# A change to a kernel

A Trainium2 kernel in Tile for eight cores. Each change is traced through the code before it is run; then its result is given, and at the end why.

## The inputs

From the reference program:

~~~python
kernel_name = 'mk_xattn_ffn_d1_seqx_r2_eda8ad'
~~~

The reference program's inputs, by name, type and shape, before any split over the cores:

~~~text
x: bfloat16 [2, 2048, 512]
ctx_1024: bfloat16 [2, 77, 512]
L0_xattn_Wq: bfloat16 [512, 512]
L0_xattn_Wk: bfloat16 [512, 512]
L0_xattn_Wv: bfloat16 [512, 512]
L0_xattn_Wp: bfloat16 [512, 512]
L0_xattn_bp: bfloat16 [512]
L0_xattn_lq1: bfloat16 [16]
L0_xattn_lk1: bfloat16 [16]
L0_xattn_lq2: bfloat16 [16]
L0_xattn_lk2: bfloat16 [16]
L0_xattn_subln_w: bfloat16 [32]
L0_ffn_gate_w: bfloat16 [8, 512]
L0_ffn_w_gate: bfloat16 [8, 2048, 512]
L0_ffn_w_up: bfloat16 [8, 2048, 512]
L0_ffn_w_down: bfloat16 [8, 512, 2048]
~~~

## The kernel

This version passes the check below. Parts that the changes do not touch are left out, as marked.

~~~python
import contextlib
import itertools
import math
import concourse.bass as bass
from concourse.libnrt import PhysicalAddress, get_dma_mask_from_physical, logical_to_physical_core_id
from concourse import mybir
from concourse.kernels.custom_comms.mesh import (
    tile_mesh_allgather_device,
    tile_mesh_alltoall_device,
)
F32 = mybir.dt.float32
BF = mybir.dt.bfloat16
I32 = mybir.dt.int32
I16 = mybir.dt.int16
ALU = mybir.AluOpType
ACTF = mybir.ActivationFunctionType
AX = mybir.AxisListType
PE, DVE, ACTE, POOL, SPE = (getattr(mybir.EngineType, n) for n in ("PE", "DVE", "Activation", "Pool", "SP"))
GROUPS = [list(range(8))]
LAM_INIT = 0.8 - 0.6 * math.exp(-0.3 * 4)
EPS = 1e-5
C8 = ("core_a", "core_b", "hbm")
def input_shard_spec():
    return {
        "x": (None, C8, None),
        "L0_ffn_w_gate": (C8, None, None),
        "L0_ffn_w_up": (C8, None, None),
        "L0_ffn_w_down": (C8, None, None),
    }
def kernel(tc, ins, outs):
    nc = tc.nc
    out = outs[0]
    with (
        tc.sbuf_pool(name="const", bufs=1) as cp,
        tc.sbuf_pool(name="work", bufs=2) as wp,
        tc.sbuf_pool(name="one", bufs=1) as op,
        tc.psum_pool(name="psum", bufs=3) as pp,
    ):
        Kernel(tc, nc, ins, out, cp, wp, op, pp).run()
class Side:
    def __init__(self, *gens):
        self.gens = list(gens)
    def step(self, n=1):
        while n > 0 and self.gens:
            try:
                next(self.gens[0])
                n -= 1
            except StopIteration:
                self.gens.pop(0)
    def drain(self):
        self.step(1 << 30)
def drive(main, side, rate):
    acc = 0.0
    for own in main:
        acc += rate if own is None else own
        n = int(acc)
        acc -= n
        side.step(n)
COLS = (((0, 256), (256, 256)), ((0, 256), (256, 128), (384, 128)))
class Kernel:
    def __init__(self, tc, nc, ins, out, cp, wp, op, pp):
        self.tc, self.nc, self.ins, self.out = tc, nc, ins, out
        self.cp, self.wp, self.op, self.pp = cp, wp, op, pp
    def big(self, dt=F32, n=1024, name="big"):
        return self.pp.tile([128, n], dt, tag="big", bufs=2, name=name)
    def sm(self, dt=F32, name="sm"):
        return self.pp.tile([128, 512], dt, tag="sm", bufs=1, name=name)
    def py(self, dt=F32, name="py"):
        return self.pp.tile([128, 512], dt, tag="py", bufs=1, name=name)
    def rt(self, n=512, dt=F32, name="rt"):
        return self.pp.tile([128, n], dt, tag="rt", bufs=2, name=name)
    def run(self):
# ... lines 73 to 81 left out
            self.start(prep)
        o = self.att_o(0)
        self.emit(prep, self.att_qt_g(1))
        for _ in range(3):
            next(o)
        q = self.att_q(1)
        for _ in range(3):
            next(q)
        with self.tc.issue_after(self.squared):
            self.emit(q)
        for _ in range(3):
            next(o)
        m = self.att_s(1)
        with self.tc.issue_after(self.scaled):
            for _ in range(2):
                next(m)
        self.emit(o)
        n = len(self.nc.cur_bb.bb.instructions)
        self.exchange(0)
        for i in self.nc.cur_bb.bb.instructions[n:]:
            if i.engine == POOL:
                self.tc.add_manual_dep(i, self.keyed.name, mybir.DependencyInfo(
                    mybir.DependencyClass.NoSync, mybir.DependencyReason.DATA), reason="issue order")
        with self.tc.issue_after(self.mid):
            for _ in range(2):
                next(m)
        with self.tc.issue_after(self.split):
            self.emit(m)
        r = self.route(0)
        next(r)
        next(r)
        next(r)
        with self.tc.issue_after(self.count):
            self.emit(self.values(1))
        self.emit(r)
        with self.tc.issue_after(self.valid), self.tc.issue_after(self.signs):
            self.emit(self.att_m_g(1))
        m = self.att_exp(1)
        next(m)
        with self.tc.issue_after(self.ranks):
            for _ in range(3):
                next(m)
        with self.tc.issue_after(self.slots):
            self.emit(m)
        with self.tc.issue_after(self.exped):
            self.nc.scalar.preload_act_table_set("silu_and_others")
        o, f = self.att_o(1), self.ffn(0)
        next(o)
        next(o)
        self.gather_dma(0)
        with self.tc.issue_after(self.fetch):
            self.clear()
        next(f)
        next(f)
        self.emit(o, self.exchange_g(1), self.route(1))
        self.gather_dma(1)
        for _ in range(18):
            next(f)
        for k in range(4):
            with self.tc.issue_after(self.down):
                self.gather(1, (k,))
            next(f)
        self.emit(f)
        f, c = self.ffn(1), itertools.chain(self.combine(0), self.combine(1))
        next(f)
        for _ in range(10):
            next(f)
            next(c)
        self.emit(c, f)
    def emit(self, *gens):
        for g in gens:
            for _ in g:
                pass
    def start(self, prep):
        self.spare = self.rt
        self.consts()
        self.maxima()
        self.warm(10)
        self.emit(self.att_ln(0))
        self.nc.scalar.activation(out=self.gc[:], in_=self.gw[:], func=ACTF.Copy, accum_out=self.gs[:])
        self.selector(1)
        self.ctx_t()
        self.warm(3)
        self.att_qt(0)
        self.front()
        c = self.consts_route()
        next(prep)
        next(c)
        next(prep)
        self.emit(c, self.values(0))
        next(self.exp0)
        next(self.exp0)
        ln = self.att_ln(1)
        self.emit(ln, self.exp0, self.keys_g(1))
    def att_m_g(self, b):
        self.att_m(b)
        yield
    def front(self):
        q, m, k0, k1 = self.att_q(0), self.att_s(0), self.keys_g(0, (0,)), self.keys_g(0, (1,))
        next(k0)
        next(q)
        self.emit(k0)
        next(q)
        next(m)
        self.emit(k1)
        for _ in range(3):
            next(q)
            next(m)
        next(q)
        self.att_m_half(0, 0)
        next(m)
        next(m)
        self.exp0 = self.att_exp(0)
        next(self.exp0)
        next(self.exp0)
        self.att_m_half(0, 1)
    def selector(self, b):
        (self.nc.vector if b == 0 else self.nc.gpsimd).tensor_scalar(
            out=self.kaug[b][96:128, :, :, :].rearrange("p c h k -> p (c h) k")[:, 0:32, :],
            in0=self.ident[96:128, 96:128].unsqueeze(2).broadcast_to([32, 32, 77]),
            scalar1=-1.0, scalar2=None, op0=ALU.mult)
    def ln1_alt(self, b):
        nc, wp, x = self.nc, self.wp, self.xs[b]
        xn = self.xn[b] = wp.tile([128, 2, 512], BF, name="xn")
        sm = wp.tile([128, 2, 2], F32, name="lasm", bufs=1)
        for j in range(2):
            nc.scalar.activation(out=xn[:, j, :], in_=x[:, j, :], func=ACTF.Copy, accum_out=sm[:, 0, j:j + 1])
            yield
        for j in range(2):
            nc.scalar.activation(out=xn[:, j, :], in_=x[:, j, :], func=ACTF.Square, accum_out=sm[:, 1, j:j + 1])
            yield
        nc.gpsimd.tensor_scalar(out=sm[:], in0=sm[:], scalar1=1.0 / 512, scalar2=None, op0=ALU.mult)
        m2 = wp.tile([128, 2], F32, name="lam2", bufs=1)
        nc.gpsimd.tensor_tensor(out=m2[:], in0=sm[:, 0, :], in1=sm[:, 0, :], op=ALU.mult)
        nc.gpsimd.tensor_tensor(out=m2[:], in0=sm[:, 1, :], in1=m2[:], op=ALU.subtract)
        nc.gpsimd.tensor_scalar(out=m2[:], in0=m2[:], scalar1=0.0, scalar2=None, op0=ALU.max)
        yield
        yield
        rs = wp.tile([128, 2], F32, name="lnrs")
        nc.scalar.activation(out=rs[:], in_=m2[:], func=ACTF.Ln, bias=self.epst[:, 0:1])
        nc.scalar.activation(out=rs[:], in_=rs[:], func=ACTF.Exp, scale=-0.5)
        nb = wp.tile([128, 2], F32, name="lanb", bufs=1)
        nc.gpsimd.tensor_tensor(out=nb[:], in0=sm[:, 0, :], in1=rs[:], op=ALU.mult)
        nc.gpsimd.tensor_scalar(out=nb[:], in0=nb[:], scalar1=-1.0, scalar2=None, op0=ALU.mult)
        yield
        yield
        for j in range(2):
            nc.scalar.activation(out=xn[:, j, :], in_=x[:, j, :], func=ACTF.Identity, scale=rs[:, j:j + 1], bias=nb[:, j:j + 1])
            yield
    def warm(self, n, into=None, after=None):
        nc = self.nc
        ps = self.rt() if into is None else into
        for i in range(n):
            if i == 0 and after is not None:
                nc.tensor.matmul(ps[:, 0:after.shape[-1]], lhsT=self.zero[:, 0:128], rhs=after, start=True, stop=True)
            else:
                nc.tensor.matmul(ps[:], lhsT=self.zero[:, 0:128], rhs=self.zero[:], start=True, stop=True)
    def load(self):
        nc, cp, ins = self.nc, self.cp, self.ins
        self.xs = [cp.tile([128, 2, 512], BF, name=f"x{b}") for b in range(2)]
        self.ctx = cp.tile([77, 2, 512], BF, name="ctx")
        wall = self.op.tile([128, 4, 4, 512], BF, name="wall", tag="b16", bufs=3)
        self.wt = {n: wall[:, i, :, :] for i, n in enumerate(["Wq", "Wk", "Wv", "Wp"])}
        def ldx(b):
            nc.sync.dma_start(out=self.xs[b][:], in_=ins["x"][b, :, :].rearrange("(p j) d -> p j d", j=2))
        def ldw(n):
            nc.sync.dma_start_transpose(out=self.wt[n], in_=ins["L0_xattn_" + n][:, :])
        nc.scalar.dma_start(out=self.ctx[:], in_=ins["ctx_1024"].rearrange("b k d -> k b d"))
        self.gw = cp.tile([8, 512], BF, name="gw")
        self.gs = cp.tile([8, 1], F32, name="gs")
        self.gc = self.op.tile([8, 512], F32, name="gc", tag="abc")
        nc.scalar.dma_start(out=self.gw[:], in_=ins["L0_ffn_gate_w"][:, :])
        ldx(0)
        ldw("Wk")
        ldw("Wq")
        ldx(1)
        ldw("Wv")
        self.bp = cp.tile([1, 512], BF, name="bp")
        nc.sync.dma_start(out=self.bp[:], in_=ins["L0_xattn_bp"][:].unsqueeze(0))
        self.lv = cp.tile([1, 4, 16], BF, name="lv")
        for i, n in enumerate(["lq1", "lk1", "lq2", "lk2"]):
            nc.sync.dma_start(out=self.lv[:, i, :], in_=ins["L0_xattn_" + n][:].unsqueeze(0))
        self.sub = cp.tile([1, 32], BF, name="sub")
        nc.sync.dma_start(out=self.sub[:], in_=ins["L0_xattn_subln_w"][:].unsqueeze(0))
        ldw("Wp")
        self.wg = cp.tile([128, 4, 2048], BF, name="wg")
        self.wu = cp.tile([128, 4, 2048], BF, name="wu")
        self.wd = cp.tile([128, 16, 512], BF, name="wd")
# ... lines 270 to 272 left out
        self.agd = [nc.dram_tensor(f"agd{b}", [1024, 1024], BF) for b in range(2)]
        self.dense = [[nc.dram_tensor(f"dense{b}{h}", [2048, w], BF) for h, (_, w) in enumerate(COLS[b])] for b in range(2)]
        self.zero = cp.tile([128, 512], BF, name="zero")
    def consts(self):
        nc, cp = self.nc, self.cp
        nc.vector.memset(self.zero[:], 0.0)
        self.epst = cp.tile([128, 1], F32, name="epst")
        nc.vector.memset(self.epst[:], EPS)
        idf = cp.tile([128, 128], BF, name="idf")
        nc.gpsimd.memset(idf[:], 0.0)
# ... lines 283 to 285 left out
        self.maskk = cp.tile([96, 6], BF, name="maskk")
# ... lines 287 to 291 left out
        self.onesf = cp.tile([1, 128], F32, name="onesf")
        nc.gpsimd.memset(self.onesf[:], 1.0)
        self.vaug = {}
        for b in range(2):
            self.vaug[b] = cp.tile([77, 16, 33], BF, name=f"vaug{b}")
            nc.gpsimd.memset(self.vaug[b][:, :, 32:33], 1.0)
        self.ones = cp.tile([128, 128], BF, name="ones")
        nc.gpsimd.memset(self.ones[:], 1.0)
        self.kaug, self.qaug = [], []
        for b in range(2):
            q = [cp.tile([128, 3, 256], BF, name=f"qaug{b}{h}") for h in range(2)]
            nc.gpsimd.memset(q[1][0:96, 2, :], 0.0)
            self.qaug.append(q)
            k = cp.tile([128, 6, 6, 77], BF, name=f"kaug{b}")
# ... lines 306 to 308 left out
    def maxima(self):
        nc, cp = self.nc, self.cp
        self.mxs = [[cp.tile([128, 2, 32], BF, name=f"mx0{h}") for h in range(2)], [cp.tile([128, 2, 32], BF, name="mx1")] * 2]
        for mx in self.mxs[0]:
            nc.gpsimd.memset(mx[:], 0.0)
    def consts_route(self):
        nc, cp = self.nc, self.cp
        gc = self.gc
        self.ghl = self.op.tile([8, 2, 512], BF, name="ghl", tag="junk")
# ... lines 318 to 322 left out
        self.ones1 = cp.tile([128, 128], BF, name="ones1")
        nc.gpsimd.memset(self.ones1[:], 1.0)
        nc.gpsimd.memset(self.ones1[0:1, :], 0.0)
        self.tri = cp.tile([128, 128], BF, name="tri")
# ... lines 327 to 329 left out
        self.iotap = cp.tile([128, 1], F32, name="iotap")
        nc.gpsimd.iota(self.iotap[:], pattern=[[0, 1]], base=0, channel_multiplier=1,
                       allow_small_or_imprecise_dtypes=True)
        self.iota1 = cp.tile([128, 64], BF, name="iota1")
        nc.gpsimd.iota(self.iota1[:], pattern=[[1, 64]], base=1, channel_multiplier=0,
                       allow_small_or_imprecise_dtypes=True)
        self.k64 = cp.tile([128, 9], F32, name="k64")
        nc.gpsimd.iota(self.k64[:], pattern=[[64, 9]], base=0, channel_multiplier=0,
                       allow_small_or_imprecise_dtypes=True)
        self.mult = cp.tile([128, 3], F32, name="mult")
# ... lines 340 to 342 left out
        for b in range(2):
            v = cp.tile([128, 16, 5], BF, name=f"v5{b}")
# ... lines 345 to 350 left out
    def prep(self):
        nc, cp = self.nc, self.cp
        lp = cp.tile([1, 2, 16], F32, name="lp")
        for i in range(2):
            nc.gpsimd.tensor_tensor(out=lp[:, i, :], in0=self.lv[:, 2 * i, :], in1=self.lv[:, 2 * i + 1, :], op=ALU.mult)
        ls = cp.tile([1, 2], F32, name="ls")
        nc.vector.tensor_reduce(out=ls[:], in_=lp[:], axis=AX.X, op=ALU.add)
        nc.scalar.activation(out=ls[:], in_=ls[:], func=ACTF.Exp)
        onesf = self.onesf
        subr = cp.tile([1, 4, 32], F32, name="subr")
        nc.gpsimd.tensor_scalar(out=subr[:], in0=self.sub[:].unsqueeze(1).broadcast_to([1, 4, 32]),
                                scalar1=1.0 - LAM_INIT, scalar2=None, op0=ALU.mult)
        yield
        nl = cp.tile([1, 1], F32, name="nl")
        nc.gpsimd.tensor_tensor(out=nl[:], in0=ls[:, 1:2], in1=ls[:, 0:1], op=ALU.subtract)
        nc.gpsimd.tensor_scalar(out=nl[:], in0=nl[:], scalar1=-LAM_INIT, scalar2=None, op0=ALU.add)
        yield
        ps = self.sm()
        nc.tensor.matmul(ps[:, 0:1], lhsT=onesf[:], rhs=nl[:], start=True, stop=True)
        nc.tensor.matmul(ps[:, 1:2], lhsT=subr[:].rearrange("a b c -> a (b c)"), rhs=onesf[:, 0:1], start=True, stop=True,
                         skip_group_check=True)
        ns = cp.tile([128, 2], F32, name="ns")
        yield
        nc.vector.tensor_copy(out=ns[:], in_=ps[:, 0:2])
        self.neglam, self.subs = ns[:, 0:1], ns[:, 1:2]
        yield
    def gate_t(self):
        nc = self.nc
        pg = self.big(dt=BF, n=512)
        for d in range(4):
            for i in range(2):
                o = (d * 2 + i) * 8
                nc.tensor.transpose(pg[:, o:o + 8], self.ghl[:, i, d * 128:(d + 1) * 128], self.ident[0:8, 0:8])
        self.gwt = self.cp.tile([128, 8, 8], BF, name="gwt")
        nc.vector.tensor_copy(out=self.gwt[:].rearrange("p a b -> p (a b)"), in_=pg[:, 0:64])
    def ctx_t(self):
        nc, cp = self.nc, self.cp
        ctxt = self.ctxt = cp.tile([128, 4, 2, 77], BF, name="ctxt")
        for b in range(2):
            ps = self.ab(0, BF)
            for d in range(4):
                nc.tensor.transpose(ps[:, d * 80:d * 80 + 77], self.ctx[:, b, d * 128:(d + 1) * 128],
                                    self.ident[0:77, 0:77])
            nc.scalar.copy(out=ctxt[:, :, b, :], in_=ps[:, 0:320].rearrange("p (d k) -> p d k", d=4)[:, :, 0:77])
    def keys(self, b):
        for _ in self.keys_g(b):
            pass
    def keys_g(self, b, gs=(0, 1)):
        nc = self.nc
        for g in gs:
            ps = self.rt()
            w = 128
            for i in range(3):
                c = 3 * g + i
                rows = 96 if c < 5 else 32
                for d in range(4):
                    nc.tensor.matmul(ps[0:rows, i * w:i * w + 77], lhsT=self.wt["Wk"][:, d, c * 96:c * 96 + rows],
                                     rhs=self.ctxt[:, d, b, :], start=d == 0, stop=d == 3, skip_group_check=True)
            pool = g or b
            if pool:
                ks = self.wp.tile([96, 3, 77], BF, name="ks")
                v = ps[:, 0:3 * w].rearrange("p (c k) -> p c k", c=3)[:, :, 0:77]
                for r, cs in ((96, slice(0, 2)), (32, slice(2, 3))) if g else ((96, slice(0, 3)),):
                    nc.scalar.copy(out=ks[0:r, cs, :], in_=v[0:r, cs, :])
            yield
            for i in range(3):
                c = 3 * g + i
                nh = 6 if c < 5 else 2
                rows = nh * 16
                src = ks[0:rows, i, :] if pool else ps[0:rows, i * w:i * w + 77]
                key = (nc.gpsimd if pool else nc.vector).tensor_tensor(
                    out=self.kaug[b][0:rows, c, 0:nh, :], in0=src.unsqueeze(1).broadcast_to([rows, nh, 77]),
                    in1=self.maskk[0:rows, 0:nh].unsqueeze(2).broadcast_to([rows, nh, 77]), op=ALU.mult)
                if pool:
                    self.keyed = key.ins
                else:
                    yield
    def values(self, b):
        nc = self.nc
        v = self.vaug[b]
        ps = self.rt()
        for d in range(4):
            nc.tensor.matmul(ps[0:77, :], lhsT=self.ctxt[:, d, b, :], rhs=self.wt["Wv"][:, d, :], start=d == 0, stop=d == 3)
        yield
        (nc.scalar.copy if b else nc.vector.tensor_copy)(out=v[:, :, 0:32], in_=ps[0:77, :].rearrange("p (h d) -> p h d", d=32))
        yield
    def layernorm(self, src, dst, split=False, dve=False):
        nc, wp = self.nc, self.wp
        mv = wp.tile([128, 2, 2], F32, name="lnmv")
        st = wp.tile([128, 2, 6], F32, name="lnst")
        for j in range(2):
            nc.vector.bn_stats(out=st[:, j, :], in_=src[j])
        for j in range(2):
            nc.vector.bn_aggr(out=mv[:, j, :], in_=st[:, j, :])
        if dve:
            ve = wp.tile([128, 2], F32, name="lnve")
            nc.vector.tensor_scalar(out=ve[:], in0=mv[:, :, 1], scalar1=EPS, scalar2=None, op0=ALU.add)
            rs = self.rsqrt(ve[:], 2)
        else:
            rs = wp.tile([128, 2], F32, name="lnrs")
            nc.scalar.activation(out=rs[:], in_=mv[:, :, 1], func=ACTF.Ln, bias=self.epst[:, 0:1])
            nc.scalar.activation(out=rs[:], in_=rs[:], func=ACTF.Exp, scale=-0.5)
        yield
        if split:
            nb = wp.tile([128, 1], F32, name="lnnb")
            nc.vector.scalar_tensor_tensor(out=nb[:], in0=mv[:, 1, 0:1], scalar=-1.0, in1=rs[:, 1:2], op0=ALU.mult, op1=ALU.mult)
        for j in range(2):
            if split and j:
                nc.scalar.activation(out=dst[j], in_=src[j], func=ACTF.Identity, scale=rs[:, j:j + 1], bias=nb[:, 0:1])
            else:
                nc.vector.tensor_scalar(out=dst[j], in0=src[j], scalar1=mv[:, j, 0:1], scalar2=rs[:, j:j + 1],
                                        op0=ALU.subtract, op1=ALU.mult)
        yield
    def rsqrt(self, x, n):
        nc, wp = self.nc, self.wp
        h = wp.tile([128, n], I32, name=f"rqh{n}", bufs=1)
        nc.vector.tensor_scalar(out=h[:], in0=x.bitcast(I32), scalar1=1, scalar2=None, op0=ALU.logical_shift_right)
        y = wp.tile([128, n], I32, name=f"rqy{n}", bufs=1)
        nc.vector.tensor_scalar(out=y[:], in0=h[:], scalar1=-1.0, scalar2=float(0x5F3759DF), op0=ALU.mult, op1=ALU.add)
        y = y[:].bitcast(F32)
        t = wp.tile([128, n], F32, name=f"rqt{n}", bufs=1)
        for _ in range(2):
            nc.vector.tensor_tensor(out=t[:], in0=y, in1=y, op=ALU.mult)
            nc.vector.scalar_tensor_tensor(out=t[:], in0=t[:], scalar=-0.5, in1=x, op0=ALU.mult, op1=ALU.mult)
            ny = wp.tile([128, n], F32, name=f"rqo{n}")
            nc.vector.scalar_tensor_tensor(out=ny[:], in0=t[:], scalar=1.5, in1=y, op0=ALU.add, op1=ALU.mult)
            y = ny[:]
        return y
    def transpose4(self, src, dst, scale=None, ps=None, act=False):
        nc = self.nc
        if ps is None:
            ps = self.sm(dt=BF)
        for d in range(4):
            nc.tensor.transpose(ps[:, d * 128:(d + 1) * 128], src[:, d * 128:(d + 1) * 128], self.ident[:])
        v = ps[:].rearrange("p (d t) -> p d t", d=4)
        if act:
            nc.scalar.activation(out=dst, in_=v, func=ACTF.Copy, scale=1.0 if scale is None else scale)
        elif scale is None:
            nc.vector.tensor_copy(out=dst, in_=v)
        else:
            nc.vector.tensor_scalar(out=dst, in0=v, scalar1=scale, scalar2=None, op0=ALU.mult)
    def spot(self, b, dt=F32):
        return self.rt(dt=dt) if b else self.big(dt=dt, n=512)
    def ab(self, b, dt=F32):
        self.turn = not self.turn
        return (self.sm if self.turn else self.py)(dt=dt) if b == 0 else self.spare(dt=dt)
    def att_ln(self, b):
        x = self.xs[b]
        xn = self.xn[b] = self.wp.tile([128, 2, 512], BF, name="xn")
        yield from self.layernorm([x[:, j, :] for j in range(2)], [xn[:, j, :] for j in range(2)], dve=b == 1)
    def att_qt(self, b):
        for _ in self.att_qt_g(b):
            pass
    def att_qt_g(self, b):
        xnt = self.xnt[b] = self.wp.tile([128, 4, 256], BF, name="xnt")
        for j in range(2):
            self.transpose4(self.xn[b][:, j, :], xnt[:, :, j * 128:(j + 1) * 128], ps=self.ab(b, BF), act=b == 0 and j == 0)
            yield
    def att_q(self, b):
        nc, qa, xnt = self.nc, self.qaug[b], self.xnt[b]
        for c in range(6):
            rows = 96 if c < 5 else 32
            ps = self.ab(b)
            for d in range(4):
                nc.tensor.matmul(ps[0:rows, 0:256], lhsT=self.wt["Wq"][:, d, c * 96:c * 96 + rows],
                                 rhs=xnt[:, d, :], start=d == 0, stop=d == 3)
            nc.scalar.activation(out=qa[c // 3][0:rows, c % 3, :], in_=ps[0:rows, 0:256], func=ACTF.Copy, scale=0.25)
            yield
    def att_s(self, b):
        nc, qa, ka = self.nc, self.qaug[b], self.kaug[b]
        mxs = self.mxs[b]
        pend = None
        for c in range(6):
            nh = 6 if c < 5 else 2
            n = nh * 77
            rhs = ka[0:96, c, 0:nh, :].rearrange("p h k -> p (h k)")
            if b == 0 or c < 2:
                ps = self.big()
                for j in range(2):
                    nc.tensor.matmul(ps[:, j * 512:j * 512 + n], lhsT=qa[c // 3][0:96, c % 3, j * 128:(j + 1) * 128], rhs=rhs,
                                     start=True, stop=True)
                nc.vector.tensor_reduce(
                    out=mxs[c // 3][:, :, c * 6:c * 6 + nh],
                    in_=ps[:].rearrange("p (a f) -> p a f", a=2)[:, :, 0:n].rearrange("p a (h k) -> p a h k", h=nh),
                    axis=AX.X, op=ALU.max)
                yield
            else:
                for j in range(2):
                    ps = self.spare()
                    nc.tensor.matmul(ps[:, 0:n], lhsT=qa[c // 3][0:96, c % 3, j * 128:(j + 1) * 128], rhs=rhs,
                                     start=True, stop=True)
                    if pend is not None:
                        pend()
                        yield
                    def pend(ps=ps, j=j, c=c, nh=nh, n=n):
                        nc.vector.tensor_reduce(out=mxs[c // 3][:, j, c * 6:c * 6 + nh],
                                                in_=ps[:, 0:n].rearrange("p (h k) -> p h k", h=nh), axis=AX.X, op=ALU.max)
        if pend is not None:
            pend()
            yield
    def att_m(self, b):
        for h in range(2):
            self.att_m_half(b, h)
    def att_m_half(self, b, h):
        nc, qa = self.nc, self.qaug[b]
        pm = self.big(dt=BF) if b == 0 and h else self.ab(b, BF)
        for j in range(2):
            nc.tensor.transpose(pm[96:128, j * 128:(j + 1) * 128], self.mxs[b][h][:, j, :], self.ident[:])
        src = pm[96:128, 0:256].unsqueeze(1).broadcast_to([32, 3, 256])
        if h == b:
            nc.scalar.copy(out=qa[h][96:128, :, :], in_=src)
        else:
            nc.vector.tensor_copy(out=qa[h][96:128, :, :], in_=src)
    def att_exp(self, b):
        nc, qa, ka = self.nc, self.qaug[b], self.kaug[b]
        pt = self.pt[b] = self.op.tile([77, 32, 256], BF, name="pt", tag="b16", bufs=3)
        for g in (0, 4, 1, 5, 2, 6, 3, 7) if b else (0, 1, 4, 5, 2, 6, 3, 7):
            ps = None
            if b == 0 and g == 0:
                halves = [self.sm()[:], self.py()[:]]
            elif g == (2 if b else 1) or b and g == 3:
                halves = [self.rt()[:] for _ in range(2)]
            else:
                ps = self.big()
                halves = [ps[:, 0:512], ps[:, 512:1024]]
            for i in range(4):
                h = 4 * g + i
                c, hh = h // 6, h % 6
                nc.tensor.matmul(halves[i // 2][0:77, (i % 2) * 256:(i % 2 + 1) * 256], lhsT=ka[:, c, hh, :], rhs=qa[c // 3][:, c % 3, :],
                                 start=True, stop=True, skip_group_check=True)
            for h0, p, n in [(4 * g, ps[0:77, :], 4)] if ps is not None else [(4 * g + 2 * i, halves[i][0:77, :], 2) for i in range(2)]:
                self.exped = nc.scalar.activation(out=pt[:, h0:h0 + n, :].rearrange("p a f -> p (a f)"), in_=p, func=ACTF.Exp).ins
            yield
    def att_o(self, b):
        nc, wp, cp = self.nc, self.wp, self.cp
        x, pt = self.xs[b], self.pt[b]
        xn2 = self.xn2[b] = cp.tile([128, 2, 512], BF, name=f"xn2_{b}")
        xn2t = wp.tile([128, 4, 256], BF, name="xn2t", bufs=1)
        atts = [wp.tile([128, 512], BF, name="att") for _ in range(2)]
        un = [(j, half) for half in range(2) for j in range(2)]
        st, sqs = {}, {}
        def pv(n):
            j, half = un[n]
            if half and b == 0:
                ps = self.big()
                parts = [ps[:, 0:512], ps[:, 512:1024]]
                st[n] = [ps[:].rearrange("p (k f) -> p k f", k=2)[:, :, 0:264].rearrange("p k (h a d) -> p k h a d", h=4, a=2)]
            else:
                parts = [self.ab(b)[:] for _ in range(2)]
                st[n] = [p[:, 0:264].rearrange("p (k h a d) -> p k h a d", k=1, h=4, a=2) for p in parts]
            for kk in range(2):
                for hh in range(4):
                    hv = half * 8 + kk * 4 + hh
                    for a in range(2):
                        o = (hh * 2 + a) * 33
                        mm = nc.tensor.matmul(parts[kk][:, o:o + 33], lhsT=pt[:, a * 16 + hv, j * 128:(j + 1) * 128],
                                              rhs=self.vaug[b][:, hv, :], start=True, stop=True, skip_group_check=True)
        def s1(n):
            r2 = wp.tile([128, 2, 4], F32, name="r2")
            cc = wp.tile([128, 2, 4], F32, name="cc")
            u = wp.tile([128, 2, 4, 32], F32, name="u", bufs=4)
            e1 = wp.tile([128, 2, 4], F32, name="e1", bufs=4)
            w = 2 // len(st[n])
            for i, p in enumerate(st[n]):
                ks = slice(i * w, (i + 1) * w)
                nc.vector.reciprocal(out=r2[:, ks], in_=p[:, :, :, 1, 32])
                nc.vector.scalar_tensor_tensor(out=cc[:, ks], in0=p[:, :, :, 0, 32], scalar=self.neglam, in1=r2[:, ks],
                                               op0=ALU.mult, op1=ALU.mult)
                nc.vector.tensor_tensor(out=u[:, ks], in0=p[:, :, :, 1, 0:32],
                                        in1=cc[:, ks].unsqueeze(3).broadcast_to([128, w, 4, 32]), op=ALU.mult)
                nc.vector.tensor_tensor(out=u[:, ks], in0=u[:, ks], in1=p[:, :, :, 0, 0:32], op=ALU.add)
                nc.scalar.activation(out=e1[:, ks], in_=p[:, :, :, 0, 32], func=ACTF.Square, scale=math.sqrt(EPS))
            uf = u[:].rearrange("p k h d -> p (k h) d")
            sq = wp.tile([128, 8, 32], BF, name="sq", bufs=3)
            self.squared = nc.scalar.activation(out=sq[:], in_=uf, func=ACTF.Square).ins
            st[n] = [uf, e1, sq]
            sqs[n] = sq
        def s2(n):
            uf, e1, sq = st[n]
            ms = wp.tile([128, 8], F32, name="ms", bufs=3)
            nc.vector.tensor_reduce(out=ms[:], in_=sq[:], axis=AX.X, op=ALU.add)
            nc.vector.scalar_tensor_tensor(out=ms[:], in0=ms[:], scalar=1.0 / 32, in1=e1[:].rearrange("p k h -> p (k h)"),
                                           op0=ALU.mult, op1=ALU.add)
            if b:
                ms = self.rsqrt(ms[:], 8)
            else:
                nc.scalar.activation(out=ms[:], in_=ms[:], func=ACTF.Ln)
                nc.scalar.activation(out=ms[:], in_=ms[:], func=ACTF.Exp, scale=-0.5)
                ms = ms[:]
            st[n] = [uf, ms]
        attt = [wp.tile([128, 4, 128], BF, name="attt") for _ in range(2)]
        pys, ex = {}, wp.tile([128, 2, 8], F32, name="ex")
        sme = wp.tile([128, 2], F32, name="sme")
        mvs = wp.tile([128, 2, 2], F32, name="lnmv")
        rss, pls, nbs = {}, {}, {}
        xb = wp.tile([128, 2, 512], BF, name="xn")
        def s3(n):
            j, half = un[n]
            uf, ms = st[n]
            t = nc.vector.tensor_tensor(out=atts[j][:, half * 256:(half + 1) * 256].rearrange("p (h d) -> p h d", d=32),
                                        in0=uf, in1=ms.unsqueeze(2).broadcast_to([128, 8, 32]), op=ALU.mult)
            self.scaled = t.ins
        def tr(n):
            j, half = un[n]
            ps = self.rt(dt=BF)
            for i in range(2):
                o = (half * 2 + i) * 128
                nc.tensor.transpose(ps[:, i * 128:(i + 1) * 128], atts[j][:, o:o + 128], self.ident[:])
            nc.scalar.activation(out=attt[j][:, half * 2:half * 2 + 2, :], in_=ps[:, 0:256].rearrange("p (d t) -> p d t", d=2),
                                 func=ACTF.Copy, scale=self.subs)
        def base(j):
            py = pys[j] = self.sm() if j else self.py()
            nc.tensor.matmul(py[:], lhsT=self.ident[:], rhs=x[:, j, :], start=True, stop=False)
            nc.tensor.matmul(py[:], lhsT=self.ones[0:1, :], rhs=self.bp[:], start=False, stop=False)
        def proj(j, half):
            for d in (2 * half, 2 * half + 1):
                nc.tensor.matmul(pys[j][:], lhsT=attt[j][:, d, :], rhs=self.wt["Wp"][:, d, :], start=False, stop=d == 3)
        def stats(j):
            sts = wp.tile([128, 6], F32, name="lnst")
            x2 = self.x2[b][j] = cp.tile([128, 512], F32, name=f"x2_{b}_{j}")
            nc.scalar.copy(out=xb[:, j, :], in_=pys[j][:])
            nc.scalar.copy(out=x2[:], in_=pys[j][:])
            nc.vector.bn_stats(out=sts[:], in_=xb[:, j, :])
            agg = nc.vector.bn_aggr(out=mvs[:, j, :], in_=sts[:])
            if j == 0:
                self.mid = agg.ins
            if b:
                if j:
                    ve = wp.tile([128, 2], F32, name="lnve")
                    nc.vector.tensor_scalar(out=ve[:], in0=mvs[:, :, 1], scalar1=EPS, scalar2=None, op0=ALU.add)
                    both = self.rsqrt(ve[:], 2)
                    rss[0], rss[1], rss[2] = both[:, 0:1], both[:, 1:2], both
                return
            rss[j] = rs = wp.tile([128, 1], F32, name="lnrs1")[:, 0:1]
            nc.scalar.activation(out=rs, in_=mvs[:, j, 1:2], func=ACTF.Ln, bias=self.epst[:, 0:1])
            nc.scalar.activation(out=rs, in_=rs, func=ACTF.Exp, scale=-0.5)
        def logits(j):
            self.transpose4(xb[:, j, :], xn2t[:, :, j * 128:(j + 1) * 128], ps=self.spot(b, BF))
            if b and j:
                pl = pls[0]
            else:
                pl = self.spot(b)
            pls[j] = pl
            o = b * j * 8
            for d in range(4):
                for i in range(2):
                    nc.tensor.matmul(pl[:, o:o + 8], lhsT=xn2t[:, d, j * 128:(j + 1) * 128], rhs=self.gwt[:, d * 2 + i, :],
                                     start=d == 0 and i == 0, stop=d == 3 and i == 1, skip_group_check=True)
            if b and j == 0:
                return
            n = 1 + b
            nm = wp.tile([128, n], F32, name=f"nm{n}")
            nc.vector.tensor_reduce(out=nm[:], in_=pl[:, 0:8 * n].rearrange("p (j e) -> p j e", j=n), axis=AX.X, op=ALU.max)
            nb = wp.tile([128, n], F32, name=f"nmb{n}")
            nc.vector.scalar_tensor_tensor(out=nb[:], in0=nm[:], scalar=-1.0, in1=rss[2] if b else rss[j], op0=ALU.mult, op1=ALU.mult)
            for k in range(2) if b else (j,):
                nbs[k] = nb[:, k:k + 1] if b else nb[:, 0:1]
        def gate(j):
            nc.scalar.activation(out=ex[:, j, :], in_=pls[j][:, b * j * 8:b * j * 8 + 8], func=ACTF.Exp, scale=rss[j], bias=nbs[j],
                                 accum_out=sme[:, j:j + 1])
        def units(n):
            s2(n)
            s3(n)
            tr(n)
# ... lines 715 to 755 left out
        sp = wp.tile([128, 2, 8, 3], BF, name="sp")
        nc.vector.tensor_copy(out=sp[:, :, :, 0], in_=ex[:])
        r1 = wp.tile([128, 2, 8], F32, name="r1")
# ... lines 759 to 765 left out
        af = cp.tile([24, 256], BF, name=f"afft{b}")
# ... lines 767 to 769 left out
        for j in range(2):
            nm = wp.tile([128, 1], F32, name="lnnm")
            nc.vector.scalar_tensor_tensor(out=nm[:], in0=mvs[:, j, 0:1], scalar=-1.0, in1=rss[j], op0=ALU.mult, op1=ALU.mult)
            nc.scalar.activation(out=xn2[:, j, :], in_=self.x2[b][j][:], func=ACTF.Identity, scale=rss[j], bias=nm[:, 0:1])
        yield
    def exchange(self, b):
        tc, cp = self.tc, self.cp
        rows = cp.tile([3, 8, 256], BF, name=f"rows{b}")
        tile_mesh_alltoall_device(tc, rows[:], self.afft[b][:], "R (S s) t -> S s R t", sizes={"s": 3}, replica_groups=GROUPS)
        tile_mesh_allgather_device(tc, self.agd[b][:, :], self.xn2[b][:].rearrange("p j d -> p (j d)"),
                                   "R p f -> S (R p) f", replica_groups=GROUPS)
        self.rows[b] = rows
    def exchange_g(self, b):
        self.exchange(b)
        for _ in range(6):
            yield
    def route(self, b):
        nc, wp, cp = self.nc, self.wp, self.cp
        rows = self.rows[b][:].rearrange("s r t -> s (r t)")
        abc = self.op.tile([128, 2048], F32, name="abc")
        junk = self.op.tile([128, 2, 1024], mybir.dt.int8, name="junk")
        cnts = {}
        if b == 0:
# ... lines 793 to 798 left out
            sg = cnts[1] = wp.tile([128, 1], F32, name="sgn")
            nc.scalar.activation(out=junk[:, 1, :], in_=wide[:], func=ACTF.Sign, scale=-1.0, bias=t, accum_out=sg[:])
            nc.scalar.copy(out=abc[:, 1024:2048], in_=wide[:])
            c2 = wp.tile([128, 2], F32, name="cnt2", bufs=1)
# ... lines 803 to 805 left out
            cnt = cnts[0] = wp.tile([128, 1], F32, name="cnt")
# ... lines 807 to 820 left out
        for k in range(3):
            if b == 0 and k == 0:
                cnt, sg = cnts[0], cnts[1]
            else:
                cnt = wp.tile([128, 1], F32, name="cnt")
                nc.vector.tensor_scalar(out=junk[:, 0, :], in0=abc[:, 0:1024], scalar1=t, scalar2=0.0, op0=ALU.is_ge, op1=ALU.add,
                                        accum_out=cnt[:])
                sg = wp.tile([128, 1], F32, name="sgn")
                self.signs = nc.scalar.activation(out=junk[:, 1, :], in_=abc[:, 1024:2048], func=ACTF.Sign, scale=-1.0, bias=t,
                                                  accum_out=sg[:]).ins
            if k:
                nlo = wp.tile([128, 1], F32, name="lo")
# ... lines 833 to 836 left out
            if k == 1:
                base = wp.tile([128, 1], F32, name="base")
                nc.vector.tensor_tensor(out=base[:], in0=self.mult[:, 2:3], in1=lo[:], op=ALU.add)
                base = base[:, 0:1]
            if k == 2:
                lo1 = wp.tile([128, 1], F32, name="lo1")
                nc.vector.tensor_scalar(out=lo1[:], in0=lo[:], scalar1=2.0 ** -21, scalar2=None, op0=ALU.add)
            yield
            val = wp.tile([128, 1], BF, name="val")
# ... lines 846 to 858 left out
            if k < 2:
                nt = wp.tile([128, 1], F32, name="thr")
                nc.vector.tensor_scalar(out=nt[:], in0=pn[:, 0:1], scalar1=step, scalar2=base, op0=ALU.mult, op1=ALU.add)
                t = nt[:, 0:1]
            if k == 0:
# ... lines 864 to 866 left out
                acol = wp.tile([128, 16], F32, name="acol")
                nc.vector.tensor_reduce(out=acol[:], in_=pcv, axis=AX.X, op=ALU.add)
        ends = []
        for e in (lo, lo1):
            nlo = wp.tile([128, 1], F32, name="lo")
# ... lines 872 to 874 left out
        mask = wp.tile([128, 2, 16], BF, name="mask")
# ... lines 876 to 879 left out
        inc = wp.tile([128, 32], F32, name="inc")
        nc.vector.tensor_tensor_scan(out=inc[:], data0=self.ones[:, 0:32], data1=mask, initial=0.0,
                                     op0=ALU.mult, op1=ALU.add)
        ee = wp.tile([128, 32], BF, name="ee")
# ... lines 884 to 888 left out
        q2 = wp.tile([128, 32], F32, name="q2")
        nc.vector.tensor_tensor(out=q2[:], in0=pq[:, 0:32], in1=mask, op=ALU.mult)
        q = wp.tile([128, 16], F32, name="q")
        nc.vector.tensor_tensor(out=q[:], in0=q2[:, 0:16], in1=q2[:, 16:32], op=ALU.add)
        ge = wp.tile([128, 16, 9], BF, name="ge")
        nc.vector.tensor_tensor(out=ge[:], in0=q[:].unsqueeze(2).broadcast_to([128, 16, 9]),
                                in1=self.k64[:].unsqueeze(1).broadcast_to([128, 16, 9]), op=ALU.is_gt)
        ohk = wp.tile([128, 16, 8], BF, name="ohk")
        nc.vector.tensor_tensor(out=ohk[:], in0=ge[:, :, 0:8], in1=ge[:, :, 1:9], op=ALU.subtract)
        ks = wp.tile([128, 16], F32, name="ksum")
        nc.vector.tensor_reduce(out=ks[:], in_=ge[:, :, 1:8], axis=AX.X, op=ALU.add)
        r = wp.tile([128, 16], F32, name="rr")
        nc.vector.scalar_tensor_tensor(out=r[:], in0=ks[:], scalar=-64.0, in1=q[:], op0=ALU.mult, op1=ALU.add)
        vk = wp.tile([128, 16, 8, 5], BF, name="vk")
        ohs = wp.tile([128, 16, 64], BF, name="oh", bufs=1)
# ... lines 904 to 918 left out
        self.idx[b] = cp.tile([128, 4], I32, name=f"idx{b}")
        self.gt[b] = cp.tile([128, 4], F32, name=f"gt{b}")
# ... lines 921 to 924 left out
    def gather_dma(self, b):
        nc = self.nc
        src = self.agd[b][:, :].rearrange("m (j d) -> (m j) d", j=2)
        self.xint[b] = self.op.tile([128, 4, 512], BF, name="xint", bufs=2)
        self.xin = []
        for k in range(4):
            xin = self.wp.tile([128, 512], BF, name="xin", bufs=4)
            self.fetch = nc.gpsimd.indirect_dma_start(out=xin[:], out_offset=None, in_=src,
                                         in_offset=bass.IndirectOffsetOnAxis(ap=self.idx[b][:, k:k + 1], axis=0))
            self.xin.append(xin)
        self.fetch = self.fetch.ins
    def gather(self, b, ks=range(4), act=False):
        for k in ks:
            self.transpose4(self.xin[k], self.xint[b][:, :, k * 128:(k + 1) * 128], ps=self.ab(b, BF), act=act)
    def clear(self):
        for b in range(2):
            for h, (_, w) in enumerate(COLS[b]):
                self.nc.gpsimd.dma_start(
                    out=self.dense[b][h][:, :].rearrange("(p g e) d -> p g (e d)", p=128, e=512 // w),
                    in_=self.zero[:].unsqueeze(1).broadcast_to([128, w // 32, 512]))
    def ffn(self, b):
        nc, wp = self.nc, self.wp
        ht = self.op.tile([128, 16, 512], BF, name="ht", tag="b16", bufs=3)
        def up(ps, i, t0, t1):
            for w, o in ((self.wg, 0), (self.wu, 512)):
                for d in range(4):
                    nc.tensor.matmul(ps[:, o + t0:o + t1], lhsT=w[:, d, i * 128:(i + 1) * 128], rhs=self.xint[b][:, d, t0:t1],
                                     start=d == 0, stop=d == 3, skip_group_check=b == 0)
        first = []
# ... lines 954 to 959 left out
        for i in range(16):
# ... lines 961 to 965 left out
            sg = wp.tile([128, 512], BF, name="sg", bufs=2)
            nc.scalar.activation(out=sg[:], in_=ps[:, 0:512], func=ACTF.Silu)
            self.act = nc.vector.tensor_tensor(out=ht[:, i, :], in0=ps[:, 512:1024], in1=sg[:], op=ALU.mult).ins
            yield
        if b == 0:
            rcv, ev = (self.op.tile([128, 2, 8, 512], BF, name=n, tag="b16", bufs=3)[:] for n in ("rcv", "ev"))
# ... lines 972 to 974 left out
        before = []
        with contextlib.ExitStack() as stack:
            for n, (c0, w) in enumerate(COLS[b]):
                scat = []
                for k in range(4):
# ... lines 980 to 984 left out
                    if n == 1:
                        y = wp.tile([128, 512], BF, name="ywide", tag="xin", bufs=4)
                    else:
                        y = wp.tile([128, 256], BF, name="y", bufs=4)
                    nc.scalar.activation(out=y[:, 0:w], in_=ps[:, 0:w], func=ACTF.Copy, scale=self.gt[b][:, k:k + 1])
                    sc = nc.gpsimd.indirect_dma_start(out=self.dense[b][n][:, :],
                                                      out_offset=bass.IndirectOffsetOnAxis(ap=self.idx[b][:, k:k + 1], axis=0),
# ... lines 992 to 995 left out
                    for i in before:
                        self.tc.add_manual_dep(sc.ins, i.name, mybir.DependencyInfo(
                            mybir.DependencyClass.NoSync, mybir.DependencyReason.DATA), reason="issue order")
                    if b and n and k == 1:
                        if n == 1:
                            self.cc = stack.enter_context(self.tc.collective(replica_groups=GROUPS, shared_outs=[rcv, ev], sems=5))
# ... lines 1002 to 1007 left out
            if b == 1:
                o = self.op.tile([128, 512], BF, name="o", bufs=2)
                self.last_sums(0, o)
                self.collect(0, o, self.swap)
                o = self.op.tile([128, 512], BF, name="olast", tag="xint", bufs=2)
# ... lines 1013 to 1016 left out
    def landing(self, n):
        c0, w = COLS[1][n]
        return self.rcv[1][:, 16 * c0:16 * (c0 + w)].rearrange("p (r f) -> p r f", r=8)
    def result(self, h):
        return self.ev[1][:, h * 4096:(h + 1) * 4096].rearrange("p (r f) -> p r f", r=8)
    def swap(self, n):
        cc, dst = self.cc, self.landing(n)
        src = self.dense[1][n][:, :].rearrange("(m j) d -> m (j d)", j=2)
        inc = cc.remote_dma_broadcast_einops(dst, src, remote_sem=cc.sems[n], rearrange="R (S p) f -> S p R f")
        trigger = self.nc.cur_bb.bb.instructions[-1]
        self.inc = inc
        if n < 2:
            self.arrived(n)
        return trigger
    def arrived(self, n):
        self.cc.wait_inc(self.cc.sems[n], self.inc, acquire=[self.landing(n)])
    def last_sums(self, n, out):
        nc, rcv = self.nc, self.landing(n)
        c0, w = COLS[1][n]
        h, q = c0 // 256, c0 % 256
        ps = self.rt()
        for r in range(8):
            nc.tensor.matmul(ps[:, 0:2 * w], lhsT=self.ident[:], rhs=rcv[:, r, :], start=r == 0, stop=r == 7)
        for j in range(2):
            nc.vector.tensor_tensor(out=out[:, j * 256 + q:j * 256 + q + w], in0=ps[:, j * w:(j + 1) * w],
                                    in1=self.x2[1][j][:, c0:c0 + w], op=ALU.add)
        if q + w == 256:
            nc.scalar.copy(out=self.result(h)[:, 0, :], in_=out[:])
# ... lines 1045 to 1061 left out
    def store(self, b, hf, ev):
        dst = self.out[b, :, hf * 256:(hf + 1) * 256].rearrange("(r p j) d -> p r j d", r=8, p=128)
        for j in range(2):
            (self.nc.scalar if j and b else self.nc.sync).dma_start(out=dst[:, :, j, :], in_=ev[:, :, j * 256:(j + 1) * 256])
    def a2a(self, b, hf):
        tc, rcv = self.tc, self.rcv[b][:, hf, :, :]
        tile_mesh_alltoall_device(tc, rcv, self.dense[b][hf][:, :].rearrange("(m j) d -> m (j d)", j=2),
                                  "R (S p) f -> S p R f", replica_groups=GROUPS)
    def combine(self, hf):
        nc, rcv, ev = self.nc, self.rcv[0][:, hf, :, :], self.ev[0][:, hf, :, :]
        acc = self.op.tile([128, 512], F32, name="acc", tag="abc")
        o = self.op.tile([128, 512], BF, name="o", bufs=2)
# ... lines 1074 to 1084 left out
~~~

## The check

Each version is built for the chip and then run in the instruction-level simulator with its race detector on. The run must end, and the outputs must be finite and agree with the reference within bounds. A version can fail by a data race, a semaphore race, a deadlock, NaN or inf, wrong values, a read of memory that it has not written, or a refusal by the build. The simulator fills memory that was never written with NaN and refuses most reads of bytes that still belong to an earlier tile. Tile gives a tile its slot at its first write; tiles of one tag take their slots in the order in which the code first writes them, while other ready work may be reordered; a deadlock over slots is found when the kernel is built.

## Change 1, to the kernel above

~~~diff
--- before.py
+++ after.py
@@ -168,11 +168,12 @@
         next(prep)
         next(c)
         next(prep)
-        self.emit(c, self.values(0))
+        self.emit(c)
+        ln = self.att_ln(1)
+        next(ln)
         next(self.exp0)
         next(self.exp0)
-        ln = self.att_ln(1)
-        self.emit(ln, self.exp0, self.keys_g(1))
+        self.emit(self.values(0), ln, self.exp0, self.keys_g(1))
     def att_m_g(self, b):
         self.att_m(b)
         yield
@@ -443,6 +444,7 @@
         for j in range(2):
             nc.vector.bn_aggr(out=mv[:, j, :], in_=st[:, j, :])
         if dve:
+            yield
             ve = wp.tile([128, 2], F32, name="lnve")
             nc.vector.tensor_scalar(out=ve[:], in0=mv[:, :, 1], scalar1=EPS, scalar2=None, op0=ALU.add)
             rs = self.rsqrt(ve[:], 2)
@@ -619,7 +621,11 @@
                 nc.vector.tensor_tensor(out=u[:, ks], in0=p[:, :, :, 1, 0:32],
                                         in1=cc[:, ks].unsqueeze(3).broadcast_to([128, w, 4, 32]), op=ALU.mult)
                 nc.vector.tensor_tensor(out=u[:, ks], in0=u[:, ks], in1=p[:, :, :, 0, 0:32], op=ALU.add)
-                nc.scalar.activation(out=e1[:, ks], in_=p[:, :, :, 0, 32], func=ACTF.Square, scale=math.sqrt(EPS))
+                if b == 0 and n < 2:
+                    nc.vector.scalar_tensor_tensor(out=e1[:, ks], in0=p[:, :, :, 0, 32], scalar=EPS, in1=p[:, :, :, 0, 32],
+                                                   op0=ALU.mult, op1=ALU.mult)
+                else:
+                    nc.scalar.activation(out=e1[:, ks], in_=p[:, :, :, 0, 32], func=ACTF.Square, scale=math.sqrt(EPS))
             uf = u[:].rearrange("p k h d -> p (k h) d")
             sq = wp.tile([128, 8, 32], BF, name="sq", bufs=3)
             self.squared = nc.scalar.activation(out=sq[:], in_=uf, func=ACTF.Square).ins
~~~

### Trace

1. Hunks in order.
 - `start`: `values(0)` moves from just after `c` to after two `exp0` steps. `ln` is created earlier and stepped once before those two steps. Touched: `rt` PSUM tag, `vaug[0]`, `xn`, `lnmv`, `lnst`.
 - `layernorm`: one extra `yield` on the `dve` path, between `bn_aggr` and `ve`.
 - `att_o.s1`: for `b == 0 and n < 2`, `e1` is made by `nc.vector.scalar_tensor_tensor` instead of a ScalarE Square. Touched: `e1` (SBUF, tag `e1`, 4 slots) and the PSUM parts of `sm`/`py`/`spare`.

2. Does the extra yield break a caller that counts steps? The printed caller is `att_ln`. `att_ln(0)` has `dve` false and is drained whole by `emit`. `att_ln(1)` now has three yields: `next(ln)` stops after the statistics, and the later `emit(..., ln, ...)` runs `ve`, `rsqrt` and both `tensor_scalar` writes. `rs` is set on that path before use, and `xn[1]` is written before `att_qt_g(1)` is emitted in `run`. The count closes.

3. Do the tags taken by the early `next(ln)` collide? `lnmv` and `lnst` have two slots each. `att_ln(0)` used the first of each, and `ln` takes the second. The next printed users, `mvs` and `sts` in `att_o(0)`, come after `ln` is drained. `self.xn[1]` is the second of two `xn` slots, as before.

4. Does `values(0)` in its new place starve the `rt` tag (2 slots)? `att_exp(0)` runs g in the order 0, 1, 4, 5, 2, 6, 3, 7. `front` steps it twice: g=0 takes `sm` and `py`, g=1 takes two `rt` tiles, each read by its Exp. The two steps in `start` are g=4 and g=5, both `big`, as are 2, 6, 3, 7. So `values(0)` takes an `rt` slot freed by a g=1 Exp, writes `ps[0:77, :]`, and its `tensor_copy` frees it. `keys_g(1)` then takes two more in turn. No tile is held across another's need, so no cycle arises.

5. Is `vaug[0]` written before its first reader? The reader is `pv` in `att_o(0)`, `rhs=self.vaug[b][:, hv, :]`, started after `self.start(prep)` returns. The copy into `v[:, :, 0:32]` is traced inside `start`, and the ones column comes from `memset` in `consts`. Both precede it, and Tile places the waits.

6. The new VectorE instruction, first by shape. For b=0, n=0 and 1 have half=0, so `pv` takes the `else` arm: two parts, `w = 2 // 2 = 1`, `ks` = 0:1 then 1:2. `p[:, :, :, 0, 32]` is [128, 1, 4], matching `e1[:, ks]`. The arithmetic is (p × EPS) × p = EPS·p², equal to Square of √EPS·p. Shape and formula agree.

7. Then by memory: where do its two tensor inputs live? `parts = [self.ab(b)[:] for _ in range(2)]` returns `sm` and `py` tiles from `self.pp`, a `psum_pool`. So `in0=p[:, :, :, 0, 32]` and `in1=p[:, :, :, 0, 32]` are both PSUM tensor operands of one VectorE instruction. The Trainium skill's PSUM page states that a VectorE instruction may take at most one tensor input from PSUM, and that a second is read as zeros with no error on the chip. The exceptions are pointer scalars and the match pairs; `in1` here is neither.

8. Do the neighbours do the same? The `cc` line has `in0` in PSUM with `in1=r2` in SBUF. The first `u` line pairs PSUM with `cc`, and the second pairs SBUF `u` with PSUM. Each has one PSUM tensor, so the new line is the only one in `s1` that breaks the rule, and it is reached on every schedule at n=0.

9. What follows if the builder lets it through? On the chip reading, `e1` would be 0 for half of batch 0's heads, so `ms` would lose only the EPS·l² term: finite, and small unless the mean square of `u` is near 1e-5·l². Whether the builder tests this rule is not shown. The other operands are legal: `e1` is fp32 in SBUF and the scalar is an immediate.

10. Weighing: the schedule moves close on `rt` slots and on `vaug[0]` ordering. The one fault is certain: an operand combination that the hardware rules do not allow, in `s1`. It would most likely meet a refusal at build; failing that, the numeric loss might stay inside the bounds. The forecast is a build refusal.

Verdict before the run: the build refuses it (chance of passing: 27 in 100).

### Result

The version was refused by the build.

~~~text
AssertionError: scalar_tensor_tensor: in0 and in1 cannot both be in PSUM; an instruction reads at most one non-scalar input from PSUM (copy one to SBUF first)
~~~

## Trying a fix

Step 7 found this fault: the message's in0 and in1 are the two `p[:, :, :, 0, 32]` operands of the new `e1` instruction. This repair gives VectorE the same product with one PSUM input per instruction, keeping the work off ScalarE.

~~~diff
--- before.py
+++ after.py
@@ -623,6 +623,6 @@
                 nc.vector.tensor_tensor(out=u[:, ks], in0=u[:, ks], in1=p[:, :, :, 0, 0:32], op=ALU.add)
                 if b == 0 and n < 2:
-                    nc.vector.scalar_tensor_tensor(out=e1[:, ks], in0=p[:, :, :, 0, 32], scalar=EPS, in1=p[:, :, :, 0, 32],
-                                                   op0=ALU.mult, op1=ALU.mult)
+                    nc.vector.tensor_scalar(out=e1[:, ks], in0=p[:, :, :, 0, 32], scalar1=EPS, scalar2=None, op0=ALU.mult)
+                    nc.vector.tensor_tensor(out=e1[:, ks], in0=e1[:, ks], in1=p[:, :, :, 0, 32], op=ALU.mult)
                 else:
                     nc.scalar.activation(out=e1[:, ks], in_=p[:, :, :, 0, 32], func=ACTF.Square, scale=math.sqrt(EPS))
~~~

The first instruction reads one PSUM tensor and writes EPS·p to `e1` in SBUF; the second pairs that SBUF slice with PSUM, as the `u` lines do. Shapes stay [128, 1, 4], no tile is added, and Tile orders the in-place update. The risk left is a fault of the moved `values(0)` or `ln` that the refusal hid, perhaps through left-out lines; steps 2 to 5 find none, so a pass is likely. Chance of passing: 88 in 100.

The patched version passed the check.

The run confirms the repair for the check; the patched version was not run on a chip. The patch cures the fault: both instructions read a single PSUM tensor, and `e1` for `b == 0 and n < 2` stays off ScalarE. It gives up the single fused instruction for two. The moves in `start` and the extra `yield` passed with it, not alone.

## Why change 1 failed

A VectorE instruction may take at most one non-scalar tensor input from PSUM, as the Trainium skill's PSUM page states and the builder enforces here for `scalar_tensor_tensor`; an immediate such as `EPS` does not count, nor does a pointer scalar, and the page also exempts the match pairs. Before the change the line was a ScalarE Square with a single tensor input, and the two-tensor lines of `s1` paired a PSUM view with `r2`, `cc` or `u` in SBUF.

On a chip. The build refuses this version, so no program exists and nothing reaches a chip.

The trace in hindsight. The forecast was right. Step 7 decided it and holds, as does step 8 on the neighbouring lines. Step 1 lists `spare` among the PSUM parts touched for `b == 0`, but `ab(0)` returns only `sm` or `py`; the result does not turn on that. The build settles the doubt in step 9, "Whether the builder tests this rule is not shown": it does test it. The patched version keeps the other edits of change 1, so the closings on `rt` slots, `vaug[0]` and the extra `yield` agree with its pass. The numeric loss that step 9 estimated was not run.

To carry over. When a ScalarE square of a PSUM view is rewritten as a VectorE instruction that multiplies the view by itself, count the tensor operands in PSUM: two views of one tile are still two PSUM inputs.
